# Two attention blocks, one with routed experts, one with spiking feed-forward

A Trainium2 kernel in raw Bass, and a series of changes to it. Each change is traced through the code, then its result is given.

The kernel runs two layers over eight groups of two sequences, each layer in its own block with one program per engine and hand-written semaphores. In the second layer every engine steps through `beside(g, p)`: the attention of group g, the front of group g + 1 and the tails of groups g - 1 to g - 3 are interleaved by slot, 40 slots to a turn. Most matrix products use high and low float16 parts; many of their PSUM banks are handed round by `Banks`, which counts fills and reads, and other buffers by `Signal` counters and plain semaphores. Sync moves data through `beside` in its own fixed order, and gpsimd does the power and spike counting. No scheduler reorders anything, so the slot order on each queue and the semaphore counts decide whether all engines can advance.

## The inputs

The reference program's inputs, by name, type and shape:

~~~text
x: float32 [16, 256, 256]
ctx_1024: float32 [16, 256, 256]
g_xattn: float32 [2]
g_ffn: float32 [2]
L0_xattn_Wq: float32 [256, 256]
L0_xattn_Wk: float32 [256, 256]
L0_xattn_Wv: float32 [256, 256]
L0_ffn_gate_w: float32 [32, 256]
L0_ffn_e_bias: float32 [32]
L0_ffn_up_w: float32 [32, 128, 256]
L0_ffn_down_w: float32 [32, 256, 128]
L0_ffn_shared_up_w: float32 [512, 256]
L0_ffn_shared_down_w: float32 [256, 512]
L1_xattn_wq: float32 [256, 256]
L1_xattn_bq: float32 [256]
L1_xattn_wk: float32 [256, 256]
L1_xattn_bk: float32 [256]
L1_xattn_wv: float32 [256, 256]
L1_xattn_bv: float32 [256]
L1_xattn_wo: float32 [256, 256]
L1_xattn_bo: float32 [256]
L1_ffn_W_fc: float32 [1024, 256]
L1_ffn_W_proj: float32 [256, 1024]
~~~

## The kernel

This version passes the check below. Parts that the changes do not touch are left out, as marked.

~~~python
from contextlib import ExitStack
import numpy as np
import concourse.bass as bass
from concourse import mybir
F32 = mybir.dt.float32
F16 = mybir.dt.float16
ALU = mybir.AluOpType
ACT = mybir.ActivationFunctionType
AX_X = mybir.AxisListType.X
P = 128
NB, SEQ, D = 16, 256, 256
DT = D // P
PAIR = 2
T = PAIR * SEQ
TT = T // P
GROUPS = NB // PAIR
EXPERTS, SHARED = 32, 4
CHUNKS = EXPERTS + SHARED
FC = 8
TOP_GROUPS, TOP_K = 4, 6
EXPERT_GROUPS = 8
ROUTED_SCALE = 2.5
HEADS, HD = 16, 16
STEPS, BETA, THRESHOLD = 5, 0.9, 1.0
EPS = 1e-5
SX = 16.0
SW = 256.0
SR = 8.0
SV = 16.0
SM = 16.0
SF = 1.0 / 16.0
BIG = 1.0e30
WEIGHTS = {}
# ... lines 34 to 39 left out
STAGES = 3
# ... lines 41 to 44 left out
ROUNDS = (7, 2)
STAGE = tuple(-(-c // (r * STAGES)) for c, r in zip(_cols, ROUNDS))
WCOLS = tuple(n * r * STAGES for n, r in zip(STAGE, ROUNDS))
CONSTS = {}
CCOLS = 0
# ... lines 50 to 53 left out
HEAD = 4
class Signal:
    def __init__(self, sem, events):
        self.sem = sem
        self.events = list(events)
    def at(self, g, event):
        return HEAD + g * len(self.events) + self.events.index(event) + 1
def wait(eng, sem, value):
    if not isinstance(value, int) or value > 0:
        eng.wait_ge(sem, value)
class Banks:
    def __init__(self, banks, full, read, steps):
        self.banks, self.full, self.read, self.steps = banks, full, read, list(steps)
    def bank(self, step):
        return self.banks[self.steps.index(step) % len(self.banks)]
    def reader(self, step):
        return self.read[self.steps.index(step) % len(self.banks)]
    def full_at(self, g, step):
        return g * len(self.steps) + self.steps.index(step) + 1
    def read_at(self, g, step, done=1):
        k, n = self.steps.index(step), len(self.banks)
        return HEAD + g * len(range(k % n, len(self.steps), n)) + k // n + done
    def wait_free(self, eng, g, step):
        wait(eng, self.reader(step), self.read_at(g, step, 0))
    def wait_full(self, eng, g, step):
        eng.wait_ge(self.full, self.full_at(g, step))
    def wait_read(self, eng, g, step):
        eng.wait_ge(self.reader(step), self.read_at(g, step))
def constants():
    c = np.zeros((P, CCOLS), np.float32)
    def put(name, a):
        o, n = CONSTS[name]
        c[:a.shape[0], o:o + n] = a.reshape(a.shape[0], n)
# ... lines 87 to 108 left out
def build(nc, x, ctx, gates, weights0, weights1, consts, ebias, bqk, bv, bo, x_mid, den_mid, out):
    with ExitStack() as whole:
        sem = lambda name: whole.enter_context(nc.semaphore(name))
        psum = [whole.enter_context(nc.psum_tensor(f"bank{b}", [P, 512], F32)) for b in range(8)]
        def sb(name, shape, dt=F32, to=whole):
            return to.enter_context(nc.sbuf_tensor(name, shape, dt))
# ... lines 115 to 125 left out
        def const(name):
            o, n = CONSTS[name]
            return table[:, o:o + n]
# ... lines 129 to 132 left out
        def weight(part, name, start, n):
            layer, at, _ = WEIGHTS[name]
            return part[layer][:, at + start:at + start + n]
# ... lines 136 to 146 left out
            def _(sp):
                for t, src in ((table[:, :], consts), (bias_qk[:, :], bqk),
                               (bias_e[:, :], ebias.partition_broadcast(P)),
                               (bias_v[:, :], bv.partition_broadcast(P)),
                               (bias_o[:, :], bo.partition_broadcast(P)),
                               (gate_in[:, :], gates.partition_broadcast(P))):
                    sp.dma_start(t, src).then_inc(consts_in, 16)
                for s in range(STAGES):
                    sp.dma_start(stage[:, s, 0:STAGE[0]], weights0[:, s * STAGE[0]:(s + 1) * STAGE[0]]) \
                      .then_inc(loaded[s], 16)
                for k, src, before, rounds in packs:
                    n = STAGE[k]
                    with sp.Fori(1 if k == 0 else 0, rounds) as i:
                        for s in range(STAGES):
                            sp.wait_ge(split, (i + before) * STAGES + s - STAGES + 1)
                            sp.dma_start(stage[:, s, 0:n], src[:, bass.ds(i * (STAGES * n) + s * n, n)]) \
                              .then_inc(loaded[s], 16)
            @block.scalar
            def _(act):
                act.wait_ge(consts_in, 6 * 16)
                nc.scalar.activation(tanh_g[:, :], gate_in[:, :], ACT.Tanh).then_inc(tanh_done, 1)
                for k, _, before, rounds in packs:
                    n = STAGE[k]
                    with act.Fori(0, rounds) as i:
                        for s in range(STAGES):
                            act.wait_ge(loaded[s], (i + before) * 16 + 16)
                            nc.scalar.activation(w_hi[k][:, bass.ds(i * (STAGES * n) + s * n, n)], stage[:, s, 0:n],
                                                 ACT.Copy, scale=SW).then_inc(rounded, 1)
            @block.vector
            def _(dve):
                nc.vector.memset(minus_half[:, :], -0.5).then_inc(setup_done, 1)
                dve.wait_ge(consts_in, 6 * 16)
                nc.vector.tensor_copy(pick16[:, :], const("pick")).then_inc(setup_done, 1)
                dve.wait_ge(tanh_done, 1)
                for k, undo in enumerate((1 / SV, 1 / SW, 1.0, 1 / STEPS)):
                    nc.vector.tensor_scalar(step_of[:, k:k + 1], tanh_g[:, k:k + 1], undo, None, ALU.mult) \
                      .then_inc(setup_done, 1)
                for k, _, before, rounds in packs:
                    n = STAGE[k]
                    with dve.Fori(0, rounds) as i:
                        for s in range(STAGES):
                            dve.wait_ge(rounded, (i + before) * STAGES + s + 1)
                            cols = bass.ds(i * (STAGES * n) + s * n, n)
                            nc.vector.scalar_tensor_tensor(out=w_lo[k][:, cols], in0=stage[:, s, 0:n], scalar=SW,
                                                           in1=w_hi[k][:, cols], op0=ALU.mult, op1=ALU.subtract) \
                              .then_inc(split, 1)
        def parts3(a_hi, a_lo, b_hi, b_lo):
            return ((a_hi, b_hi), (a_hi, b_lo), (a_lo, b_hi))
# ... lines 195 to 213 left out
        with ExitStack() as first:
# ... lines 215 to 254 left out
            FILL = {"ctx0": 0, "ctx1": 0, "k0": 2, "k1": 3, "v0": 4, "v1": 5, "x0": 7, "x1": 7, "q0": 9, "q1": 10,
# ... lines 256 to 279 left out
            def previous(sig, g, k):
                return HEAD + g * len(sig.events) + k + 1
# ... lines 282 to 374 left out
                def high(step, hi, scale):
                    yield FILL[step]
                    ring.wait_full(act, g, step)
                    nc.scalar.activation(hi, ring.bank(step)[:, :], ACT.Copy, scale=scale).then_inc(hi_done.sem, 1)
# ... lines 379 to 419 left out
            def low_of_bank(dve, rg, sig, g, step, key, hi, lo, scale, cols=slice(None), rows=slice(None)):
                dve.wait_ge(sig.sem, sig.at(g, key))
                nc.vector.scalar_tensor_tensor(out=lo, in0=rg.bank(step)[rows, cols], scalar=scale, in1=hi,
                                               op0=ALU.mult, op1=ALU.subtract).then_inc(rg.reader(step), 1)
            def attend_dve(dve, i, j):
                p, g = j, 2 * i + j
                def low(step, hi, lo, scale):
                    yield FILL[step]
                    low_of_bank(dve, ring, hi_done, g, step, step, hi, lo, scale)
# ... lines 429 to 495 left out
            def router(dve, g):
                V = nc.vector
                def done(ins):
                    dve.drain()
# ... lines 500 to 547 left out
                def power(k):
                    pool.wait_ge(norm.sem, norm.at(g, f"var{k}"))
                    nc.gpsimd.tensor_tensor(rstd[:, :], var_eps[:, :], minus_half[:, :], ALU.pow) \
                      .then_inc(rsqrt.sem, 1)
# ... lines 552 to 565 left out
            def experts_pe(pe, i, j):
                p, g = j, 2 * i + j
                def up(e):
                    wait(pe, relu_done.sem, previous(relu_done, g, e - 2))
                    product(pe, hbank[e % 2][:, :],
                            [(weight(w_hi, "up", (e * DT + dt) * P, P), weight(w_lo, "up", (e * DT + dt) * P, P),
                              xf_hi[p][:, dt, :], xf_lo[p][:, dt, :]) for dt in range(DT)]).then_inc(up_done.sem, 1)
                def spread(e):
                    wait(pe, gated_done.sem, previous(gated_done, g, e - 1))
                    pe.matmul(cbank[:, :], pick16[0:96, e:e + 1].to_broadcast([96, P]), comb_t[p][:, :],
                              start=True, stop=True).then_inc(cb_done.sem, 1)
                def down(e):
                    pe.wait_ge(hid_lo_done.sem, hid_lo_done.at(g, e))
                    if e == 0:
                        wait(pe, x_done.sem, previous(x_done, g, -1))
                    for tt in range(TT):
                        hi, lo = (h[:, e % 3, tt * P:(tt + 1) * P] for h in (hid_hi, hid_lo))
# ... lines 583 to 600 left out
            def experts_act(act, i, j):
                g = 2 * i + j
                for e in range(CHUNKS + 1):
                    if e < CHUNKS:
                        act.wait_ge(up_done.sem, up_done.at(g, e))
                        wait(act, hid_done.sem, previous(hid_done, g, e - 2))
                        nc.scalar.activation(relu[:, e % 2, :], hbank[e % 2][:, :], ACT.Relu, scale=1 / (SX * SW)) \
                          .then_inc(relu_done.sem, 1)
                    if e >= 1:
                        act.wait_ge(hid_done.sem, hid_done.at(g, e - 1))
                        wait(act, down_done.sem, previous(down_done, g, e - 4))
                        nc.scalar.activation(hid_hi[:, (e - 1) % 3, :], hid[:, (e - 1) % 3, :], ACT.Copy) \
                          .then_inc(hid_hi_done.sem, 1)
                    yield
            def experts_dve(dve, i, j):
                p, g = j, 2 * i + j
                for e in range(CHUNKS + 1):
                    if e < EXPERTS:
                        dve.wait_ge(relu_done.sem, relu_done.at(g, e))
                        dve.wait_ge(cb_done.sem, cb_done.at(g, e))
                        wait(dve, hid_done.sem, previous(hid_done, g, e - 2))
                        nc.vector.tensor_tensor(gated[:, e % 2, :], relu[:, e % 2, :], cbank[:, :], ALU.mult) \
                          .then_inc(gated_done.sem, 1)
# ... lines 624 to 634 left out
            def experts_pool(pool, i, j):
                g = 2 * i + j
                for e in range(CHUNKS):
                    if e < EXPERTS:
                        pool.wait_ge(gated_done.sem, gated_done.at(g, e))
                    else:
                        pool.wait_ge(relu_done.sem, relu_done.at(g, e))
                    wait(pool, hid_lo_done.sem, previous(hid_lo_done, g, e - 3))
                    by = gated if e < EXPERTS else relu
                    nc.gpsimd.tensor_tensor(hid[:, e % 3, :], relu[:, e % 2, :], by[:, e % 2, :], ALU.mult) \
                      .then_inc(hid_done.sem, 1)
                    yield
            def experts_sp(sp, i, j):
                g = 2 * i + j
                sp.wait_ge(x_done.sem, x_done.at(g, 1))
                sp.dma_start(x_mid[g], x_tok[j][:, :, :]).then_inc(x_out[j], 16)
            def both(eng, attend, experts):
                for _ in attend(eng, 0, 0):
# ... lines 653 to 660 left out
            def _(sp):
                attend_sp(sp, 0, 0)
                attend_sp(sp, 0, 1)
                with sp.Fori(0, GROUPS // 2 - 1) as i:
                    for j in range(2):
                        experts_sp(sp, i, j)
                        attend_sp(sp, i + 1, j)
                for j in range(2):
                    experts_sp(sp, GROUPS // 2 - 1, j)
                for j in range(2):
                    sp.wait_ge(x_out[j], 16 * (GROUPS // 2))
            @block.tensor
            def _(pe):
                pe.wait_ge(preset, 1)
                both(pe, attend_pe, experts_pe)
            @block.scalar
            def _(act):
                both(act, attend_act, experts_act)
            @block.vector
            def _(dve):
                for p in range(2):
                    nc.vector.memset(comb_t[p][64:96, :], 0.0)
                nc.vector.memset(g_pad[:, :, EXPERT_GROUPS:], BIG)
                nc.vector.memset(e_pad[:, :, EXPERTS:], BIG).then_inc(preset, 1)
                dve.wait_ge(preset, 1)
                both(dve, attend_dve, experts_dve)
            @block.gpsimd
            def _(pool):
                for s in (norm, rsqrt, hi_done, lo_done, turned, combined, up_done, relu_done, cb_done, gated_done,
                          hid_done, hid_hi_done, hid_lo_done, down_done, x_done):
                    pool.sem_inc(s.sem, HEAD)
                for s in ring.read:
                    pool.sem_inc(s, HEAD)
                both(pool, attend_pool, experts_pool)
        layer0.close()
        with ExitStack() as second:
# ... lines 697 to 712 left out
            NPR = 4
# ... lines 714 to 720 left out
            proj = sb("proj", [P, 2, D], to=second)
            xf_hi, xf_lo = (sb(f"xf1_{n}", [P, DT, T], F16, second) for n in ("hi", "lo"))
            relu = sb("relu1", [P, 2, T], to=second)
            hid = sb("hid1", [P, 2, T], to=second)
            hid_hi, hid_lo = (sb(f"hid1_{n}", [P, 2, T], F16, second) for n in ("hi", "lo"))
            drive, leak, spike, spikes = (sb(n, [P, TT * D], to=second) for n in ("drive", "leak", "spike", "spikes"))
            mem = [sb(f"mem{k}", [P, TT * D], to=second) for k in range(2)]
            acc, ubank = psum[0:2], psum[2]
            heads = range(HEADS)
            ROW = HEADS + 4
            SLOTS = PAIR * ROW
            MAX = tuple(b * ROW for b in range(PAIR))
            TURN = tuple(b * ROW + HEADS for b in range(PAIR))
            MIX_LAG = 2
            firsts = Banks(psum[3:5], sem("b_first_full"), [sem(f"b_first_read{b}") for b in range(2)],
                           [s for b in range(PAIR) for s in (*(f"{b}max{h}" for h in heads), f"{b}turn")])
            seconds = Banks(psum[5:6], sem("b_second_full"), [sem("b_second_read")],
                            [f"{b}exp{h}" for b in range(PAIR) for h in heads])
            FRONT = {s: 2 + 2 * n for n, s in enumerate(("ctx0", "ctx1", "k0", "k1", "x0", "x1", "q0", "q1", "v0", "v1"))}
            front = Banks(psum[6:7], sem("b_front_full"), [sem("b_front_read")], list(FRONT))
            MIXED = tuple((b + 2) * ROW for b in range(PAIR))
            DIVIDE = (MIXED[0] + 5, MIXED[1] + 6)
            WO = (DIVIDE[1] - 1, DIVIDE[1] + 3)
            NORM, F_AT, UP_AT, UP_STEP, DOWN_LAG = WO[1] + 2, WO[1] + 5, WO[1] + 8, 4, 6
            DRIVE_AT = UP_AT + UP_STEP * (FC - 1) + DOWN_LAG + 1
            FIRE_STEP = 3
            def fire_slot(k, c):
                return DRIVE_AT + 4 + FIRE_STEP * (2 * (k - 2) + c) // 2
            FIRED_AT = fire_slot(STEPS, 1) + 2
            tail = Banks(psum[7:8], sem("b_tail_full"), [sem("b_tail_read")],
                         ["wo0", "wo1", "f0", "f1"] + [f"up{f}" for f in range(FC)])
            TAIL_TURNS = (FIRED_AT + 1) // SLOTS
            x_in, ctx_in, res_in, x_out = (sem(f"b_{n}") for n in ("x_in", "ctx_in", "res_in", "x_out"))
            norm = Signal(sem("b_norm"), ["var0", "xn0"])
            norm_f = Signal(sem("b_norm_f"), ["var0", "xn0"])
            rsqrt, rsqrt_f = Signal(sem("b_rsqrt"), ["0"]), Signal(sem("b_rsqrt_f"), ["0"])
            front_hi = Signal(sem("b_front_hi"), ["ctx0", "ctx1", "k0", "k1", "x0", "x1", "q0", "q1"])
            front_lo = Signal(sem("b_front_lo"), ["k0", "k1", "q0", "q1"])
            values = Signal(sem("b_values"), range(TT))
            stacked = [sem(f"b_stacked{b}") for b in range(PAIR)]
            STACKED = 6 * 16
# ... lines 762 to 786 left out
            block = second.enter_context(nc.Block())
            def exists(g, first=0):
                return not isinstance(g, int) or first <= g < GROUPS
            def groups(eng, front_of, attention_of, tail_of):
                def beside(g, p):
                    sides = [tail_of(eng, g - turn, (p + turn) % 2, turn)
                             for turn in range(TAIL_TURNS, 0, -1) if exists(g - turn)]
                    if exists(g + 1):
                        sides.append(front_of(eng, g + 1, 1 - p))
                    run(attention_of(eng, g, p), *sides)
                run(iter(()), front_of(eng, 0, 0))
                for g in range(TAIL_TURNS):
                    beside(g, g % 2)
                with eng.Fori(0, (GROUPS - 1 - TAIL_TURNS) // 2) as i:
                    for k in range(TAIL_TURNS, TAIL_TURNS + 2):
                        beside(i * 2 + k, k % 2)
                for g in range(GROUPS - 1, GROUPS + TAIL_TURNS):
                    beside(g, g % 2)
            def in_turn(turn, steps):
                for slot, work, *args in sorted(steps, key=lambda s: s[0]):
                    if slot // SLOTS == turn:
                        yield slot % SLOTS
                        work(*args)
            def load(sp, g):
                sp.dma_start(ctx_tok[:, :, :], ctx[g]).then_inc(ctx_in, 16)
                sp.dma_start(x_tok[:, :, :], x_mid[g]).then_inc(x_in, 16)
            def stack(sp, g, p, b):
                for stack, first_tile, roles in ((k_stack, 0, (qk_hi, qk_hi, qk_lo)), (q_stack, 2, (qk_hi, qk_lo, qk_hi))):
# ... lines 815 to 817 left out
            def stack_max(sp, g, b):
                firsts.wait_read(sp, g, f"{b}turn")
                sp.dma_start(q_stack[b][96:97, :, :], max_hi[:, :]).then_inc(max_stacked, 16)
                sp.dma_start(q_stack[b][97:98, :, :], max_lo[:, :]).then_inc(max_stacked, 16)
            def invert(sp, g, b):
                n = g * PAIR + b + 1
                sp.wait_ge(mix_read.sem, mix_read.at(g, f"{b}1"))
                sp.dma_start(den[:, :], mixed[HD:HD + 97:32, :, :]).then_inc(den_in, 16)
                sp.wait_ge(inverted.sem, inverted.at(g, b))
                sp.dma_start(den_mid[b].rearrange("c (r k) -> (c r) k", k=den.shape[1]), den_inv[:, :]).then_inc(den_saved, 16)
                sp.wait_ge(den_saved, 16 * n)
                for c in range(4):
                    sp.dma_start(inverse[32 * c:32 * c + 32, :, :].rearrange("p n q -> p (n q)"),
                                 den_mid[b, c].partition_broadcast(32)).then_inc(inverse_in, 16)
            @block.sync
            def _(sp):
                load(sp, 0)
                sp.wait_ge(preset, 1 + PAIR)
                def stacks(g, p, b):
                    sp.wait_ge(front_lo.sem, front_lo.at(g, "q1"))
                    if exists(g - 1):
                        sp.sem_inc(passed, 1)
                        seconds.wait_full(sp, g - 1, f"{b}exp{HEADS - 1}")
                    stack(sp, g, p, b)
                def beside(g, p):
                    if exists(g - 1):
                        stack_max(sp, g - 1, 0)
                    if exists(g + 1):
                        sp.wait_ge(norm.sem, norm.at(g, "xn0"))
                        sp.sem_inc(passed, 1)
                        front.wait_full(sp, g, "ctx1")
                        load(sp, g + 1)
                    if exists(g - 2):
                        invert(sp, g - 2, 1)
                    if exists(g):
                        stacks(g, p, 0)
                    if exists(g - 1):
                        stack_max(sp, g - 1, 1)
                        invert(sp, g - 1, 0)
                    if exists(g):
                        stacks(g, p, 1)
                for g in range(TAIL_TURNS):
                    beside(g, g % 2)
                with sp.Fori(0, (GROUPS - 1 - TAIL_TURNS) // 2) as i:
                    for k in range(TAIL_TURNS, TAIL_TURNS + 2):
                        beside(i * 2 + k, k % 2)
                for g in range(GROUPS - 1, GROUPS + 3):
                    beside(g, g % 2)
                sp.wait_ge(x_out, HEAD + 16 * GROUPS)
            def front_pe(pe, g, p):
                def fill(step):
                    front.wait_free(pe, g, step)
                    return front.bank(step)
# ... lines 871 to 900 left out
            def attention_pe(pe, g, p):
                def maxima(b, h):
                    if h == 0:
                        pe.wait_ge(stacked[b], (g + 1) * STACKED)
                    firsts.wait_free(pe, g, f"{b}max{h}")
                    bank = firsts.bank(f"{b}max{h}")
                    for qt in range(2):
                        mm = pe.matmul(bank[:, qt * SEQ:(qt + 1) * SEQ], q_stack[b][0:96, h, qt * P:(qt + 1) * P],
                                       k_stack[b][0:96, h, :], start=True, stop=True)
                    mm.then_inc(firsts.full, 1)
                def turn(b):
                    for h in (HEADS - 2, HEADS - 1):
                        firsts.wait_read(pe, g, f"{b}max{h}")
                    bank = firsts.bank(f"{b}turn")
                    for qt in range(2):
                        mm = pe.transpose(bank[0:HEADS, qt * P:(qt + 1) * P], row_max[:, qt, :], ident)
                    mm.then_inc(firsts.full, 1)
                def scores(g, b, h):
                    if h == 0:
                        pe.wait_ge(max_stacked, (g * PAIR + b + 1) * 32)
                    seconds.wait_free(pe, g, f"{b}exp{h}")
                    bank = seconds.bank(f"{b}exp{h}")
                    for kt in range(2):
                        mm = pe.matmul(bank[:, kt * SEQ:(kt + 1) * SEQ], k_stack[b][0:98, h, kt * P:(kt + 1) * P],
                                       q_stack[b][0:98, h, :], start=True, stop=True)
                    mm.then_inc(seconds.full, 1)
                def mix(g, p, b, h):
                    n, half, c = h // 8, (h // 4) % 2, h % 4
                    if h == 0:
                        pe.wait_ge(values.sem, values.at(g, 2 * b + 1))
                    if h % 8 == 0:
                        pe.wait_ge(mix_read.sem, mix_read.at(g, f"{b}{n}") - 1)
                    seconds.wait_read(pe, g, f"{b}exp{h}")
                    for kt in range(2):
                        mm = pe.matmul(ubank[32 * c:32 * c + 32, half * SEQ:(half + 1) * SEQ],
# ... lines 936 to 958 left out
            def tail_pe(pe, g, p, turn):
                def turn_f(dt):
                    if dt == 0:
                        pe.wait_ge(norm_f.sem, norm_f.at(g, "xn0"))
                    tail.wait_free(pe, g, f"f{dt}")
                    transposes(pe, tail.bank(f"f{dt}"), xn, dt).then_inc(tail.full, 1)
# ... lines 965 to 973 left out
                    for tt in range(TT):
                        hi, lo = (h[:, f % 2, tt * P:(tt + 1) * P] for h in (hid_hi, hid_lo))
                        for n, (a, b) in enumerate(parts3(hi, lo, weight(w_hi, "proj", f * D, D),
                                                          weight(w_lo, "proj", f * D, D))):
                            mm = pe.matmul(acc[tt // 2][:, (tt % 2) * D:(tt % 2 + 1) * D], a, b,
                                           start=f == 0 and n == 0 and tt % 2 == 0,
                                           stop=f == FC - 1 and n == 2, skip_group_check=True)
                    mm.then_inc(down_done.sem, 1)
                yield from in_turn(turn, [(WO[b], project_out, pe, g, b) for b in range(PAIR)]
                                   + [(F_AT + 2 * dt, turn_f, dt) for dt in range(DT)]
                                   + [(UP_AT + UP_STEP * f, up, f) for f in range(FC)]
                                   + [(UP_AT + UP_STEP * f + DOWN_LAG, down, f) for f in range(FC)])
            @block.tensor
            def _(pe):
                pe.wait_ge(preset, 1 + PAIR)
                groups(pe, front_pe, attention_pe, tail_pe)
            def front_act(act, g, p):
                def high(step, hi):
                    yield FRONT[step]
                    front.wait_full(act, g, step)
                    nc.scalar.activation(hi, front.bank(step)[:, :], ACT.Copy, scale=SX).then_inc(front_hi.sem, 1)
                def biased(first, s, n):
                    for m in range(2):
                        yield FRONT[f"{s}{m}"]
                        front.wait_full(act, g, f"{s}{m}")
                        nc.scalar.activation(qk[:, m, :], front.bank(f"{s}{m}")[:, :], ACT.Identity,
                                             bias=bias_qk[:, n + m:n + m + 1], scale=1 / (SX * SW)) \
                          .then_inc(front.reader(f"{s}{m}"), 1)
                        front.wait_read(act, g, f"{s}{m}")
                        if s == "k":
                            for st in stacked:
                                wait(act, st, (g - 1) * STACKED)
                        nc.scalar.activation(qk_hi[p][:, first + m, :], qk[:, m, :], ACT.Copy).then_inc(front_hi.sem, 1)
                for dt in range(DT):
                    yield from high(f"ctx{dt}", ct_hi[:, dt, :])
                yield from biased(0, "k", 2)
                for dt in range(DT):
                    yield from high(f"x{dt}", xt_hi[:, dt, :])
                yield from biased(2, "q", 0)
            def attention_act(act, g, p):
# ... lines 1014 to 1017 left out
                for s in range(SLOTS):
                    b, h = divmod(s, ROW)
                    gb, bb = (g, 0) if b == 1 else (g - 1, 1)
                    if exists(gb):
# ... lines 1022 to 1024 left out
                        if h in heads:
                            seconds.wait_full(act, gb, f"{bb}exp{h}")
                            act.wait_ge(mixing.sem, mixing.at(gb, f"{bb}head{h}") - NPR)
                            nc.scalar.activation(prob[:, h % NPR, :, :], seconds.bank(f"{bb}exp{h}")[:, :],
                                                 ACT.Exp, scale=float(HD) ** -0.5) \
                              .then_inc(seconds.reader(f"{bb}exp{h}"), 1)
                    if exists(g) and h == HEADS:
                        firsts.wait_full(act, g, f"{b}turn")
                        wait(act, max_stacked, (g * PAIR + b) * 32)
                        nc.scalar.activation(max_hi[:, :], firsts.bank(f"{b}turn")[0:HEADS, 0:SEQ], ACT.Copy,
                                             scale=-1 / SM).then_inc(max_high.sem, 1)
                    yield
            def tail_act(act, g, p, turn):
                def high_att(b):
                    act.wait_ge(att_done.sem, att_done.at(g, b))
                    nc.scalar.activation(att_hi[:, :, :], att[:, :, :], ACT.Copy).then_inc(att_high.sem, 1)
                def high_f(dt):
                    tail.wait_full(act, g, f"f{dt}")
                    nc.scalar.activation(xf_hi[:, dt, :], tail.bank(f"f{dt}")[:, :], ACT.Copy, scale=SX) \
# ... lines 1044 to 1049 left out
                def high(f):
                    act.wait_ge(hid_done.sem, hid_done.at(g, f))
                    act.wait_ge(down_done.sem, down_done.at(g, f) - 2)
                    nc.scalar.activation(hid_hi[:, f % 2, :], hid[:, f % 2, :], ACT.Copy).then_inc(hid_hi_done.sem, 1)
                def drive_out():
                    act.wait_ge(down_done.sem, down_done.at(g, FC - 1))
                    act.wait_ge(fired.sem, fired.at(g, 0) - 1)
                    for n in range(2):
                        nc.scalar.activation(drive[:, n * 2 * D:(n + 1) * 2 * D], acc[n][:, :], ACT.Copy,
                                             scale=1 / (SW * SF)).then_inc(driven.sem, 1)
                def square(f):
                    tail.wait_read(act, g, f"up{f}")
                    act.wait_ge(hid_lo_done.sem, hid_lo_done.at(g, f) - 2)
                    nc.scalar.activation(hid[:, f % 2, :], relu[:, f % 2, :], ACT.Square).then_inc(hid_done.sem, 1)
                def load_x():
                    wait(act, x_out, HEAD + 16 * (g - 1))
                    act.dma_start(x_res[p][:, :, :], x_mid[g]).then_inc(res_in, 16)
                def store_x():
                    act.wait_ge(fired.sem, fired.at(g, 0))
                    act.dma_start(out[g], x_res[p][:, :, :]).then_inc(x_out, 16)
                yield from in_turn(turn, [(WO[0] - 3, load_x), (FIRED_AT + 1, store_x)]
                                   + [(DIVIDE[b], high_att, b) for b in range(PAIR)]
                                   + [(F_AT + 2 * dt, high_f, dt) for dt in range(DT)]
                                   + [(UP_AT + UP_STEP * f, rectify, f) for f in range(FC)]
                                   + [(UP_AT + UP_STEP * f + 1, square, f) for f in range(FC)]
                                   + [(UP_AT + UP_STEP * f + 2, high, f) for f in range(FC)]
                                   + [(DRIVE_AT, drive_out)])
            @block.scalar
            def _(act):
                groups(act, front_act, attention_act, tail_act)
            V = nc.vector
            def front_dve(dve, g, p):
                def low(step, hi, lo):
                    yield FRONT[step] + 1
                    low_of_bank(dve, front, front_hi, g, step, step, hi, lo, SX)
                def low_qk(first, s):
                    for m in range(2):
                        yield FRONT[f"{s}{m}"] + 1
                        dve.wait_ge(front_hi.sem, front_hi.at(g, f"{s}{m}"))
                        V.tensor_tensor(qk_lo[p][:, first + m, :], qk[:, m, :], qk_hi[p][:, first + m, :], ALU.subtract) \
                         .then_inc(front_lo.sem, 1)
                for dt in range(DT):
                    yield from low(f"ctx{dt}", ct_hi[:, dt, :], ct_lo[:, dt, :])
                yield FRONT["k0"]
                dve.wait_ge(x_in, 16 * (g + 1))
                moments_of(dve, norm, x_tok)
                yield from low_qk(0, "k")
                yield FRONT["k1"] + 1
                normalise(dve, norm, 0, rsqrt, g, x_tok)
                for dt in range(DT):
                    yield from low(f"x{dt}", xt_hi[:, dt, :], xt_lo[:, dt, :])
                yield from low_qk(2, "q")
                for n in range(2):
                    yield FRONT[f"v{n}"] + 1
                    front.wait_full(dve, g, f"v{n}")
                    if n == 0:
                        wait(dve, mixing.sem, mixing.at(g - 2, f"1head{HEADS - 1}"))
                    for half in range(2):
                        ins = V.scalar_tensor_tensor(
                            out=v_one[p][:, 2 * n + half, :, 0:HD],
                            in0=front.bank(f"v{n}")[:, half * D:(half + 1) * D].rearrange("p (h d) -> p h d", h=HEADS),
                            scalar=1 / (SX * SW), in1=bias_v[:, :].rearrange("p (h d) -> p h d", h=HEADS),
                            op0=ALU.mult, op1=ALU.add).then_inc(values.sem, 1)
                    dve.wait_ge(values.sem, values.at(g, 2 * n + 1))
                    dve.sem_inc(front.reader(f"v{n}"), 1)
            def attention_dve(dve, g, p):
                for s in range(SLOTS):
                    b, h = divmod(s, ROW)
                    if exists(g) and h in heads:
                        firsts.wait_full(dve, g, f"{b}max{h}")
                        V.tensor_reduce(row_max[:, :, h], firsts.bank(f"{b}max{h}")[:, :].rearrange("p (q k) -> p q k", q=2),
                                        AX_X, ALU.max).then_inc(firsts.reader(f"{b}max{h}"), 1)
                    if exists(g) and h == HEADS:
                        low_of_bank(dve, firsts, max_high, g, f"{b}turn", f"{b}max", max_hi[:, :], max_lo[:, :],
                                    -1 / SM, cols=slice(0, SEQ), rows=slice(0, HEADS))
                    yield
            def tail_dve(dve, g, p, turn):
                xs = x_res[p][:, :, :].rearrange("p t d -> p (t d)")
                def invert(b):
                    dve.wait_ge(den_in, 16 * (g * PAIR + b + 1))
                    V.reciprocal(den_inv[:, :], den[:, :]).then_inc(inverted.sem, 1)
                def divide(b):
                    dve.wait_ge(inverse_in, 64 * (g * PAIR + b + 1))
                    dve.wait_ge(att_low.sem, att_low.at(g, b) - 1)
                    V.tensor_tensor(att[:, :, :], mixed[:, :, :], inverse[:, :, :], ALU.mult).then_inc(att_done.sem, 1)
                def low_att(b):
                    dve.wait_ge(att_high.sem, att_high.at(g, b))
                    V.tensor_tensor(att_lo[:, :, :].rearrange("p n q -> p (n q)"), att[:, :, :].rearrange("p n q -> p (n q)"),
                                    att_hi[:, :, :].rearrange("p n q -> p (n q)"), ALU.subtract).then_inc(att_low.sem, 1)
                def add_attention(b):
                    tail.wait_full(dve, g, f"wo{b}")
                    V.scalar_tensor_tensor(out=proj[:, :, :], in0=tail.bank(f"wo{b}")[:, :].rearrange("p (q d) -> p q d", q=2),
# ... lines 1142 to 1144 left out
                    if b == 0:
                        dve.wait_ge(res_in, 16 * (g + 1))
                    rows = x_res[p][:, 2 * b:2 * b + 2, :]
                    V.scalar_tensor_tensor(out=rows, in0=proj[:, :, :], scalar=step_of[:, 2:3], in1=rows,
                                           op0=ALU.mult, op1=ALU.add).then_inc(x_mixed.sem, 1)
                def moments_f():
                    dve.wait_ge(x_mixed.sem, x_mixed.at(g, 1))
                    moments_of(dve, norm_f, x_res[p])
                def low_f(dt):
                    low_of_bank(dve, tail, tail_hi, g, f"f{dt}", f"f{dt}", xf_hi[:, dt, :], xf_lo[:, dt, :], SX)
                def low_hid(f):
# ... lines 1156 to 1168 left out
                    if k > 3:
                        dve.wait_ge(counted.sem, counted.at(g, (k - 2, c)))
                    V.scalar_tensor_tensor(out=mem[k % 2][:, cols], in0=before[:, cols], scalar=THRESHOLD,
                                           in1=leak[:, cols], op0=ALU.is_gt, op1=ALU.subtract, reverse1=True) \
                     .then_inc(potential.sem, 1)
                def add_spikes():
                    dve.wait_ge(counted.sem, counted.at(g, (STEPS, 1)))
                    V.scalar_tensor_tensor(out=xs, in0=spikes[:, :], scalar=step_of[:, 3:4], in1=xs,
                                           op0=ALU.mult, op1=ALU.add).then_inc(fired.sem, 1)
                yield from in_turn(turn, [(WO[b] + 1, add_attention, b) for b in range(PAIR)]
                                   + [(MIXED[b] + b, invert, b) for b in range(PAIR)]
                                   + [(DIVIDE[b], divide, b) for b in range(PAIR)]
                                   + [(DIVIDE[b] + 1, low_att, b) for b in range(PAIR)]
                                   + [(NORM, moments_f), (NORM + 1, normalise, dve, norm_f, 0, rsqrt_f, g, x_res[p])]
                                   + [(F_AT + 2 * dt + 1, low_f, dt) for dt in range(DT)]
                                   + [(UP_AT + UP_STEP * f + 3, low_hid, f) for f in range(FC)]
                                   + [(fire_slot(k, c), integrate, k, c) for k in range(2, STEPS + 1) for c in range(2)]
                                   + [(FIRED_AT, add_spikes)])
            @block.vector
            def _(dve):
                for t in k_stack:
                    V.memset(t[:, :, :].bitcast(F32), 0.0)
                dve.drain()
                for t in k_stack:
                    V.memset(t[96:98, :, :], SM)
                for t in v_one:
                    ins = V.memset(t[:, :, :, HD:], 1.0)
                ins.then_inc(preset, 1)
                groups(dve, front_dve, attention_dve, tail_dve)
            def power(pool, sig, rs, g):
                pool.wait_ge(sig.sem, sig.at(g, "var0"))
                nc.gpsimd.tensor_tensor(rstd[:, :], var_eps[:, :], minus_half[:, :], ALU.pow).then_inc(rs.sem, 1)
            def front_pool(pool, g, p):
                yield FRONT["k0"]
                power(pool, norm, rsqrt, g)
            def tail_pool(pool, g, p, turn):
                def count(k, c):
                    cols = slice(c * 2 * D, (c + 1) * 2 * D)
                    if k == 1:
                        pool.wait_ge(driven.sem, driven.at(g, c))
                        pool.sem_inc(pool_passed, 1)
                        pool.wait_ge(fired.sem, fired.at(g, 0) - 1)
                        pool.sem_inc(pool_passed, 1)
                        nc.gpsimd.tensor_scalar(spikes[:, cols], drive[:, cols], THRESHOLD, None, ALU.is_gt) \
# ... lines 1213 to 1223 left out
                yield from in_turn(turn, [(NORM, power, pool, norm_f, rsqrt_f, g)]
                                   + [(DRIVE_AT + 1, count, 1, c) for c in range(2)]
                                   + [(fire_slot(k, c), count, k, c) for k in range(2, STEPS + 1) for c in range(2)])
            @block.gpsimd
            def _(pool):
                for s in heads_start:
                    pool.sem_inc(s.sem, HEAD)
                for s in (*firsts.read, *seconds.read, *front.read, *tail.read, x_out):
                    pool.sem_inc(s, HEAD)
                for t in q_stack:
                    nc.gpsimd.memset(t[:, :, :].bitcast(F32), 0.0).then_inc(preset, 1)
                groups(pool, front_pool, lambda pool, g, p: iter(range(SLOTS)), tail_pool)
def kernel(**inputs):
    import concourse.bacc as _bacc
    from concourse.bass_utils import run_bass_kernel_spmd as _run
    a = {k: np.asarray(v) for k, v in inputs.items()}
    def tokens(v):
        return np.ascontiguousarray(v.reshape(GROUPS, TT, P, D).transpose(0, 2, 1, 3))
    def rows(w, cols=None):
        w = w if cols is None else w[:, cols]
        return w.reshape(DT, P, -1).transpose(1, 0, 2).reshape(P, -1)
    def up(w):
        return w.reshape(-1, P, DT, P).transpose(3, 0, 2, 1).reshape(P, -1)
    def down(w):
        return w.reshape(D, -1, P).transpose(2, 1, 0).reshape(P, -1)
# ... lines 1249 to 1273 left out
    aps = [nc.dram_tensor(k, v.shape, F32, kind="ExternalInput").ap() for k, v in arrays.items()]
    x_mid = nc.dram_tensor("x_mid", (GROUPS, P, TT, D), F32, kind="Internal").ap()
    out = nc.dram_tensor("out_x", (GROUPS, P, TT, D), F32, kind="ExternalOutput").ap()
    den_mid = nc.dram_tensor("den_mid", (PAIR, 4, 4 * SEQ), F32, kind="Internal").ap()
# ... lines 1278 to 1282 left out
~~~

## The check

Each version is built for the chip and then run in the instruction-level simulator with its race detector on. The run must end, and the outputs must be finite and agree with the reference within bounds. A version can fail by a data race (a PSUM bank conflict among them), a semaphore race, a deadlock, NaN or inf, wrong values, a read of memory that it has not written, or a refusal by the build. The simulator fills memory that was never written with NaN and refuses most reads of bytes that still belong to an earlier tile.

## Change 1, to the kernel above

This one passes the check and is taken as given; a later change starts from it.

~~~diff
--- before.py
+++ after.py
@@ -745,11 +745,11 @@
             DRIVE_AT = UP_AT + UP_STEP * (FC - 1) + DOWN_LAG + 1
             FIRE_STEP = 3
             def fire_slot(k, c):
-                return DRIVE_AT + 4 + FIRE_STEP * (2 * (k - 2) + c) // 2
-            FIRED_AT = fire_slot(STEPS, 1) + 2
+                return DRIVE_AT + 1 + FIRE_STEP * (2 * (k - 2) + c) // 2
+            FIRED_AT = DRIVE_AT + 1 + FIRE_STEP * STEPS
             tail = Banks(psum[7:8], sem("b_tail_full"), [sem("b_tail_read")],
                          ["wo0", "wo1", "f0", "f1"] + [f"up{f}" for f in range(FC)])
-            TAIL_TURNS = (FIRED_AT + 1) // SLOTS
+            TAIL_TURNS = FIRED_AT // SLOTS
             x_in, ctx_in, res_in, x_out = (sem(f"b_{n}") for n in ("x_in", "ctx_in", "res_in", "x_out"))
             norm = Signal(sem("b_norm"), ["var0", "xn0"])
             norm_f = Signal(sem("b_norm_f"), ["var0", "xn0"])
@@ -831,8 +831,8 @@
                                  den_mid[b, c].partition_broadcast(32)).then_inc(inverse_in, 16)
             @block.sync
             def _(sp):
+                sp.wait_ge(preset, 1)
                 load(sp, 0)
-                sp.wait_ge(preset, 1 + PAIR)
                 def stacks(g, p, b):
                     sp.wait_ge(front_lo.sem, front_lo.at(g, "q1"))
                     if exists(g - 1):
@@ -842,6 +842,9 @@
                 def beside(g, p):
                     if exists(g - 1):
                         stack_max(sp, g - 1, 0)
+                    if exists(g - 2):
+                        wait(sp, x_out, HEAD + 16 * (g - 3))
+                        sp.dma_start(x_res[p][:, :, :], x_mid[g - 2]).then_inc(res_in, 16)
                     if exists(g + 1):
                         sp.wait_ge(norm.sem, norm.at(g, "xn0"))
                         sp.sem_inc(passed, 1)
@@ -856,6 +859,9 @@
                         invert(sp, g - 1, 0)
                     if exists(g):
                         stacks(g, p, 1)
+                    if exists(g - 3):
+                        sp.wait_ge(fired.sem, fired.at(g - 3, 0))
+                        sp.dma_start(out[g - 3], x_res[1 - p][:, :, :]).then_inc(x_out, 16)
                 for g in range(TAIL_TURNS):
                     beside(g, g % 2)
                 with sp.Fori(0, (GROUPS - 1 - TAIL_TURNS) // 2) as i:
@@ -980,12 +986,12 @@
                                            stop=f == FC - 1 and n == 2, skip_group_check=True)
                     mm.then_inc(down_done.sem, 1)
                 yield from in_turn(turn, [(WO[b], project_out, pe, g, b) for b in range(PAIR)]
-                                   + [(F_AT + 2 * dt, turn_f, dt) for dt in range(DT)]
+                                   + [(F_AT + dt, turn_f, dt) for dt in range(DT)]
                                    + [(UP_AT + UP_STEP * f, up, f) for f in range(FC)]
                                    + [(UP_AT + UP_STEP * f + DOWN_LAG, down, f) for f in range(FC)])
             @block.tensor
             def _(pe):
-                pe.wait_ge(preset, 1 + PAIR)
+                pe.wait_ge(preset, 1)
                 groups(pe, front_pe, attention_pe, tail_pe)
             def front_act(act, g, p):
                 def high(step, hi):
@@ -1061,14 +1067,7 @@
                     tail.wait_read(act, g, f"up{f}")
                     act.wait_ge(hid_lo_done.sem, hid_lo_done.at(g, f) - 2)
                     nc.scalar.activation(hid[:, f % 2, :], relu[:, f % 2, :], ACT.Square).then_inc(hid_done.sem, 1)
-                def load_x():
-                    wait(act, x_out, HEAD + 16 * (g - 1))
-                    act.dma_start(x_res[p][:, :, :], x_mid[g]).then_inc(res_in, 16)
-                def store_x():
-                    act.wait_ge(fired.sem, fired.at(g, 0))
-                    act.dma_start(out[g], x_res[p][:, :, :]).then_inc(x_out, 16)
-                yield from in_turn(turn, [(WO[0] - 3, load_x), (FIRED_AT + 1, store_x)]
-                                   + [(DIVIDE[b], high_att, b) for b in range(PAIR)]
+                yield from in_turn(turn, [(DIVIDE[b], high_att, b) for b in range(PAIR)]
                                    + [(F_AT + 2 * dt, high_f, dt) for dt in range(DT)]
                                    + [(UP_AT + UP_STEP * f, rectify, f) for f in range(FC)]
                                    + [(UP_AT + UP_STEP * f + 1, square, f) for f in range(FC)]
@@ -1080,7 +1079,7 @@
             V = nc.vector
             def front_dve(dve, g, p):
                 def low(step, hi, lo):
-                    yield FRONT[step] + 1
+                    yield FRONT[step]
                     low_of_bank(dve, front, front_hi, g, step, step, hi, lo, SX)
                 def low_qk(first, s):
                     for m in range(2):
@@ -1186,13 +1185,13 @@
                                    + [(FIRED_AT, add_spikes)])
             @block.vector
             def _(dve):
-                for t in k_stack:
+                for t in (*q_stack, *k_stack):
                     V.memset(t[:, :, :].bitcast(F32), 0.0)
                 dve.drain()
                 for t in k_stack:
                     V.memset(t[96:98, :, :], SM)
                 for t in v_one:
-                    ins = V.memset(t[:, :, :, HD:], 1.0)
+                    ins = V.memset(t[:, :, :, :], 1.0)
                 ins.then_inc(preset, 1)
                 groups(dve, front_dve, attention_dve, tail_dve)
             def power(pool, sig, rs, g):
@@ -1230,8 +1229,6 @@
                     pool.sem_inc(s.sem, HEAD)
                 for s in (*firsts.read, *seconds.read, *front.read, *tail.read, x_out):
                     pool.sem_inc(s, HEAD)
-                for t in q_stack:
-                    nc.gpsimd.memset(t[:, :, :].bitcast(F32), 0.0).then_inc(preset, 1)
                 groups(pool, front_pool, lambda pool, g, p: iter(range(SLOTS)), tail_pool)
 def kernel(**inputs):
     import concourse.bacc as _bacc
~~~

## Change 2, on top of change 1

~~~diff
--- before.py
+++ after.py
@@ -986,7 +986,7 @@
                                            stop=f == FC - 1 and n == 2, skip_group_check=True)
                     mm.then_inc(down_done.sem, 1)
                 yield from in_turn(turn, [(WO[b], project_out, pe, g, b) for b in range(PAIR)]
-                                   + [(F_AT + dt, turn_f, dt) for dt in range(DT)]
+                                   + [(F_AT + 2 * dt, turn_f, dt) for dt in range(DT)]
                                    + [(UP_AT + UP_STEP * f, up, f) for f in range(FC)]
                                    + [(UP_AT + UP_STEP * f + DOWN_LAG, down, f) for f in range(FC)])
             @block.tensor
@@ -1079,7 +1079,7 @@
             V = nc.vector
             def front_dve(dve, g, p):
                 def low(step, hi, lo):
-                    yield FRONT[step]
+                    yield FRONT[step] + 1
                     low_of_bank(dve, front, front_hi, g, step, step, hi, lo, SX)
                 def low_qk(first, s):
                     for m in range(2):
~~~

The change puts turn_f back at F_AT + 2 * dt on the tensor engine and low back one slot after FRONT[step] on the vector engine. Two things are to be checked: whether each front bank read by low is released before the fill that waits for it without a cycle of waits, and whether turn_f(1) still precedes the up steps that take the same tail bank.

`front` has one bank and ten steps, so `wait_free` for step k asks for `HEAD` + 10g + k reads, the last being the read of the step before. `FRONT` gives ctx0, ctx1 and k0 the slots 2, 4 and 6, and x0, x1 and q0 the slots 10, 12 and 14. DVE's `low` now releases the bank in slots 3, 5, 11 and 13, each one slot ahead of the next step. It waits for `front_hi`, which ACT's `high` raises in slots 2, 4, 10 and 12 after waiting only for `front.full`. The waits run fill, `high`, `low`, next fill in slot order, so they form no circle.

`tail` also has one bank, and its list runs f0, f1, up0. PE has `turn_f(0)` at 74, `turn_f(1)` at 76 and `up(0)` at 77. `turn_f(1)` needs the read of f0, made by `low_f(0)` at 75 after `high_f(0)` at 74. `high_f(1)` at 76 and `low_f(1)` at 77 need only `turn_f(1)` from PE, which is already issued, so `up(0)` finds the bank in list order.

Verdict: it passes the check.

Result: the version passed the check.

## Change 3, on top of change 2

~~~diff
--- before.py
+++ after.py
@@ -745,8 +745,8 @@
             DRIVE_AT = UP_AT + UP_STEP * (FC - 1) + DOWN_LAG + 1
             FIRE_STEP = 3
             def fire_slot(k, c):
-                return DRIVE_AT + 1 + FIRE_STEP * (2 * (k - 2) + c) // 2
-            FIRED_AT = DRIVE_AT + 1 + FIRE_STEP * STEPS
+                return DRIVE_AT + 4 + FIRE_STEP * (2 * (k - 2) + c) // 2
+            FIRED_AT = fire_slot(STEPS, 1) + 2
             tail = Banks(psum[7:8], sem("b_tail_full"), [sem("b_tail_read")],
                          ["wo0", "wo1", "f0", "f1"] + [f"up{f}" for f in range(FC)])
             TAIL_TURNS = FIRED_AT // SLOTS
@@ -831,8 +831,8 @@
                                  den_mid[b, c].partition_broadcast(32)).then_inc(inverse_in, 16)
             @block.sync
             def _(sp):
-                sp.wait_ge(preset, 1)
                 load(sp, 0)
+                sp.wait_ge(preset, 1 + PAIR)
                 def stacks(g, p, b):
                     sp.wait_ge(front_lo.sem, front_lo.at(g, "q1"))
                     if exists(g - 1):
@@ -991,7 +991,7 @@
                                    + [(UP_AT + UP_STEP * f + DOWN_LAG, down, f) for f in range(FC)])
             @block.tensor
             def _(pe):
-                pe.wait_ge(preset, 1)
+                pe.wait_ge(preset, 1 + PAIR)
                 groups(pe, front_pe, attention_pe, tail_pe)
             def front_act(act, g, p):
                 def high(step, hi):
@@ -1083,7 +1083,7 @@
                     low_of_bank(dve, front, front_hi, g, step, step, hi, lo, SX)
                 def low_qk(first, s):
                     for m in range(2):
-                        yield FRONT[f"{s}{m}"] + 1
+                        yield FRONT[f"{s}{m}"]
                         dve.wait_ge(front_hi.sem, front_hi.at(g, f"{s}{m}"))
                         V.tensor_tensor(qk_lo[p][:, first + m, :], qk[:, m, :], qk_hi[p][:, first + m, :], ALU.subtract) \
                          .then_inc(front_lo.sem, 1)
@@ -1185,13 +1185,13 @@
                                    + [(FIRED_AT, add_spikes)])
             @block.vector
             def _(dve):
-                for t in (*q_stack, *k_stack):
+                for t in k_stack:
                     V.memset(t[:, :, :].bitcast(F32), 0.0)
                 dve.drain()
                 for t in k_stack:
                     V.memset(t[96:98, :, :], SM)
                 for t in v_one:
-                    ins = V.memset(t[:, :, :, :], 1.0)
+                    ins = V.memset(t[:, :, :, HD:], 1.0)
                 ins.then_inc(preset, 1)
                 groups(dve, front_dve, attention_dve, tail_dve)
             def power(pool, sig, rs, g):
@@ -1229,6 +1229,8 @@
                     pool.sem_inc(s.sem, HEAD)
                 for s in (*firsts.read, *seconds.read, *front.read, *tail.read, x_out):
                     pool.sem_inc(s, HEAD)
+                for t in q_stack:
+                    nc.gpsimd.memset(t[:, :, :].bitcast(F32), 0.0).then_inc(preset, 1)
                 groups(pool, front_pool, lambda pool, g, p: iter(range(SLOTS)), tail_pool)
 def kernel(**inputs):
     import concourse.bacc as _bacc
~~~

The change restores the later firing slots, the gpsimd zeroing of q_stack and the 1 + PAIR preset waits, and runs low_qk in its FRONT slot. Two things are to be checked: whether sync's wait on fired at the end of beside can be met before later steps need sync, and whether low_qk's earlier wait on front_hi leaves DVE, ACT and PE free of a cycle of waits.

`fire_slot(STEPS, 1)` is 112 + 4 + 10 = 126, `FIRED_AT` is 128 and `TAIL_TURNS` is 3. `add_spikes` of group g - 3 is thus in slot 8 of DVE's `beside(g)`, two slots after the last `count` and `integrate`. Sync waits for it behind `stacks(g, p, 1)`. Its next steps are `stack_max` of batch 0, needed by the scores that ACT's exps wait for from slot 20, and the next `x_res` load, needed by `add_attention(0)` at 66, slot 26. Slot 8 depends on neither, so the wait on `fired` ends first.

`low_qk` now stands in slots 6, 8, 14 and 16, where ACT's `biased` raises `front_hi`. `biased` waits for the PE fill, for its own read, and, for k, for `stacked` at `(g - 1) * STACKED`, which covers stacks up to group g - 2. The fill waits for the preceding read: for k0 that is `low` of ctx1 in slot 5, for q0 `low` of x1 in slot 13. None needs the `low_qk` of its own slot, so there is no circle.

`preset` receives one increment from DVE and two from gpsimd; both waits ask for `1 + PAIR` = 3, all of them.

Verdict: it passes the check.

Result: the version passed the check.

## Change 4, to the kernel above

~~~diff
--- before.py
+++ after.py
@@ -1080,11 +1080,11 @@
             V = nc.vector
             def front_dve(dve, g, p):
                 def low(step, hi, lo):
-                    yield FRONT[step] + 1
+                    yield FRONT[step]
                     low_of_bank(dve, front, front_hi, g, step, step, hi, lo, SX)
                 def low_qk(first, s):
                     for m in range(2):
-                        yield FRONT[f"{s}{m}"] + 1
+                        yield FRONT[f"{s}{m}"]
                         dve.wait_ge(front_hi.sem, front_hi.at(g, f"{s}{m}"))
                         V.tensor_tensor(qk_lo[p][:, first + m, :], qk[:, m, :], qk_hi[p][:, first + m, :], ALU.subtract) \
                          .then_inc(front_lo.sem, 1)
~~~

The change makes the vector engine run low and low_qk in the slot of their front step instead of one slot later. Two things are to be checked: whether DVE's earlier wait on front_hi depends on no scalar or tensor work that itself needs a later DVE instruction, and whether qk and the front bank are still read by DVE before ACT or PE overwrites them.

DVE's `low` moves to slots 2, 4, 10 and 12, and `low_qk` to 6, 8, 14 and 16. In those slots ACT runs `high` and `biased`, which wait for `front.full`; for k, `biased` also waits for `stacked` at `(g - 1) * STACKED`, the stacks of group g - 2 and earlier. PE's fill of step k waits for `HEAD` + 10g + k reads, all of earlier steps, the nearest of them at least two slots back, or one slot back for v1. `normalise` keeps slot 9, ahead of x0 in slot 10. Each slot therefore runs PE, ACT, DVE, and neither of the first two needs the DVE front step of that slot.

The `front` bank's reader for ctx and x is raised by `low_of_bank` itself, after DVE has read the bank, so the next fill cannot come earlier. `low_qk` reads `qk` and `qk_hi[p]`, not the bank. ACT rewrites `qk[:, 0, :]` for q0 after the q0 fill, which needs the read by `low` of x1 in slot 12, queued behind `low_qk` for k0 and k1. The next group's k0 fill needs `low` of ctx1, queued behind `low_qk` for q1. Both reads of `qk` precede its overwrites.

Verdict: it passes the check.

Result: the version passed the check.

## Change 5, to the kernel above

~~~diff
--- before.py
+++ after.py
@@ -727,7 +727,7 @@
             mem = [sb(f"mem{k}", [P, TT * D], to=second) for k in range(2)]
             acc, ubank = psum[0:2], psum[2]
             heads = range(HEADS)
-            ROW = HEADS + 4
+            ROW = HEADS + 5
             SLOTS = PAIR * ROW
             MAX = tuple(b * ROW for b in range(PAIR))
             TURN = tuple(b * ROW + HEADS for b in range(PAIR))
@@ -741,7 +741,7 @@
             MIXED = tuple((b + 2) * ROW for b in range(PAIR))
             DIVIDE = (MIXED[0] + 5, MIXED[1] + 6)
             WO = (DIVIDE[1] - 1, DIVIDE[1] + 3)
-            NORM, F_AT, UP_AT, UP_STEP, DOWN_LAG = WO[1] + 2, WO[1] + 5, WO[1] + 8, 4, 6
+            NORM, F_AT, UP_AT, UP_STEP, DOWN_LAG = WO[1] + 2, WO[1] + 5, WO[1] + 9, 4, 6
             DRIVE_AT = UP_AT + UP_STEP * (FC - 1) + DOWN_LAG + 1
             FIRE_STEP = 3
             def fire_slot(k, c):
@@ -1068,7 +1068,7 @@
                     act.wait_ge(fired.sem, fired.at(g, 0))
                     act.dma_start(out[g], x_res[p][:, :, :]).then_inc(x_out, 16)
                 yield from in_turn(turn, [(WO[0] - 3, load_x), (FIRED_AT + 1, store_x)]
-                                   + [(DIVIDE[b], high_att, b) for b in range(PAIR)]
+                                   + [(DIVIDE[b] + 1, high_att, b) for b in range(PAIR)]
                                    + [(F_AT + 2 * dt, high_f, dt) for dt in range(DT)]
                                    + [(UP_AT + UP_STEP * f, rectify, f) for f in range(FC)]
                                    + [(UP_AT + UP_STEP * f + 1, square, f) for f in range(FC)]
@@ -1084,7 +1084,7 @@
                     low_of_bank(dve, front, front_hi, g, step, step, hi, lo, SX)
                 def low_qk(first, s):
                     for m in range(2):
-                        yield FRONT[f"{s}{m}"] + 1
+                        yield FRONT[f"{s}{m}"]
                         dve.wait_ge(front_hi.sem, front_hi.at(g, f"{s}{m}"))
                         V.tensor_tensor(qk_lo[p][:, first + m, :], qk[:, m, :], qk_hi[p][:, first + m, :], ALU.subtract) \
                          .then_inc(front_lo.sem, 1)
@@ -1100,7 +1100,7 @@
                     yield from low(f"x{dt}", xt_hi[:, dt, :], xt_lo[:, dt, :])
                 yield from low_qk(2, "q")
                 for n in range(2):
-                    yield FRONT[f"v{n}"] + 1
+                    yield FRONT[f"v{n}"]
                     front.wait_full(dve, g, f"v{n}")
                     if n == 0:
                         wait(dve, mixing.sem, mixing.at(g - 2, f"1head{HEADS - 1}"))
@@ -1178,7 +1178,7 @@
                 yield from in_turn(turn, [(WO[b] + 1, add_attention, b) for b in range(PAIR)]
                                    + [(MIXED[b] + b, invert, b) for b in range(PAIR)]
                                    + [(DIVIDE[b], divide, b) for b in range(PAIR)]
-                                   + [(DIVIDE[b] + 1, low_att, b) for b in range(PAIR)]
+                                   + [(DIVIDE[b] + 2, low_att, b) for b in range(PAIR)]
                                    + [(NORM, moments_f), (NORM + 1, normalise, dve, norm_f, 0, rsqrt_f, g, x_res[p])]
                                    + [(F_AT + 2 * dt + 1, low_f, dt) for dt in range(DT)]
                                    + [(UP_AT + UP_STEP * f + 3, low_hid, f) for f in range(FC)]
~~~

The change lengthens ROW by one slot, delays UP_AT, high_att and low_att by one more slot, and runs low_qk and the value steps in their own FRONT slots. Two things are to be checked: whether add_attention(0), divide(1), high_att and low_att keep an order that protects att, att_hi and att_lo, and whether the recomputed TAIL_TURNS and slots leave all engines' waits satisfiable.

`ROW` = 21 makes `DIVIDE` (47, 69) and `WO` (68, 72). On DVE `add_attention(0)` and `divide(1)` share 69; `in_turn` sorts by slot alone and the sort is stable, so `add_attention`, listed first, runs first. It waits until wo0 is full, when `project_out(0)` has read `att_hi` and `att_lo`. `high_att(1)` at 70 then waits for `att_done`, and `low_att(1)` at 71 for `att_high`. `divide(1)` waits for `low_att(0)` at 49, itself behind `high_att(0)` at 48, so `att` is protected too.

`UP_AT` is 81, `DRIVE_AT` 116, `FIRED_AT` 132 and `TAIL_TURNS` 133 // 42 = 3, so `Fori` keeps two trips. The single `tail` bank needs up7 of the older group before wo0: up7 at 109 is slot 25 of turn 2, wo0 at 68 is slot 26 of turn 1. `store_x` at 133 is slot 7, ahead of `load_x` at 65, slot 23. `add_spikes` is slot 6, ahead of `drive_out` in slot 32. `low_qk` shares the slot of the ACT step it waits for. Each of these waits looks back or stays within its slot.

Verdict: it passes the check.

Result: the version passed the check.

## Change 6, on top of change 2

~~~diff
--- before.py
+++ after.py
@@ -745,8 +745,8 @@
             DRIVE_AT = UP_AT + UP_STEP * (FC - 1) + DOWN_LAG + 1
             FIRE_STEP = 3
             def fire_slot(k, c):
-                return DRIVE_AT + 1 + FIRE_STEP * (2 * (k - 2) + c) // 2
-            FIRED_AT = DRIVE_AT + 1 + FIRE_STEP * STEPS
+                return DRIVE_AT + 4 + FIRE_STEP * (2 * (k - 2) + c) // 2
+            FIRED_AT = fire_slot(STEPS, 1) + 2
             tail = Banks(psum[7:8], sem("b_tail_full"), [sem("b_tail_read")],
                          ["wo0", "wo1", "f0", "f1"] + [f"up{f}" for f in range(FC)])
             TAIL_TURNS = FIRED_AT // SLOTS
@@ -831,7 +831,6 @@
                                  den_mid[b, c].partition_broadcast(32)).then_inc(inverse_in, 16)
             @block.sync
             def _(sp):
-                sp.wait_ge(preset, 1)
                 load(sp, 0)
                 def stacks(g, p, b):
                     sp.wait_ge(front_lo.sem, front_lo.at(g, "q1"))
@@ -991,7 +990,7 @@
                                    + [(UP_AT + UP_STEP * f + DOWN_LAG, down, f) for f in range(FC)])
             @block.tensor
             def _(pe):
-                pe.wait_ge(preset, 1)
+                pe.wait_ge(preset, 1 + PAIR)
                 groups(pe, front_pe, attention_pe, tail_pe)
             def front_act(act, g, p):
                 def high(step, hi):
@@ -1185,13 +1184,13 @@
                                    + [(FIRED_AT, add_spikes)])
             @block.vector
             def _(dve):
-                for t in (*q_stack, *k_stack):
-                    V.memset(t[:, :, :].bitcast(F32), 0.0)
+                for t in k_stack:
+                    V.memset(t[96:P, :, :].bitcast(F32), 0.0)
                 dve.drain()
                 for t in k_stack:
                     V.memset(t[96:98, :, :], SM)
                 for t in v_one:
-                    ins = V.memset(t[:, :, :, :], 1.0)
+                    ins = V.memset(t[:, :, :, HD:], 1.0)
                 ins.then_inc(preset, 1)
                 groups(dve, front_dve, attention_dve, tail_dve)
             def power(pool, sig, rs, g):
@@ -1229,6 +1228,8 @@
                     pool.sem_inc(s.sem, HEAD)
                 for s in (*firsts.read, *seconds.read, *front.read, *tail.read, x_out):
                     pool.sem_inc(s, HEAD)
+                for t in q_stack:
+                    nc.gpsimd.memset(t[96:P, :, :].bitcast(F32), 0.0).then_inc(preset, 1)
                 groups(pool, front_pool, lambda pool, g, p: iter(range(SLOTS)), tail_pool)
 def kernel(**inputs):
     import concourse.bacc as _bacc
~~~

The change restores the later firing slots, zeroes only rows 96:P of q_stack and k_stack, fills only v_one's HD: columns, and drops sync's preset wait. Two things are to be checked: whether stack's DMAs write every element of rows 0:96 of q_stack and k_stack that the matmuls read, and whether sync's other waits order stack and stack_max after the memsets.

`stack` loops over two stacks with three roles each, and `STACKED = 6 * 16` counts one DMA per role. A role's source is two tiles of 128 partitions by the 256 columns of one sequence: 65536 elements, or 16 heads times `HD` = 16 rows times 256. Three roles supply 48 rows for each head. `maxima` reads `q_stack[b][0:96, h, qt * P:(qt + 1) * P]`, 96 rows, and `k_stack[b][0:96, h, :]`. The other 48 rows got their value only from the memset of the whole tensor, and both memsets now begin at row 96.

The order of sync's work holds. `stacks` waits for `front_lo` of q1, which DVE raises after ACT's `front_hi`, which needs a PE fill, and PE first waits for `preset` at 3: DVE's increment and gpsimd's two. `stack_max` waits for a turn read, later still.

The first place breaks. `layer0.close()` gave back space that the second layer's tensors can take, so `maxima` for batch 0, head 0 of the first group reads `q_stack[0]` rows that were never written and can still belong to layer 0's tiles. On a chip the leftovers in both stacks would enter the scores.

Verdict: it reads memory that it has not written, or goes out of bounds.

Result: the version read memory that it had not written, or went out of bounds.

~~~text
RuntimeError: Attempt to read data for sbuf tensor q_stack0 (id: 90) accessed memory that's potentially conflicting with
  - w0_lo (line 114, 
~~~

## Change 7, on top of change 5

~~~diff
--- before.py
+++ after.py
@@ -1084,7 +1084,7 @@
                     low_of_bank(dve, front, front_hi, g, step, step, hi, lo, SX)
                 def low_qk(first, s):
                     for m in range(2):
-                        yield FRONT[f"{s}{m}"]
+                        yield FRONT[f"{s}{m}"] + 1
                         dve.wait_ge(front_hi.sem, front_hi.at(g, f"{s}{m}"))
                         V.tensor_tensor(qk_lo[p][:, first + m, :], qk[:, m, :], qk_hi[p][:, first + m, :], ALU.subtract) \
                          .then_inc(front_lo.sem, 1)
@@ -1100,7 +1100,7 @@
                     yield from low(f"x{dt}", xt_hi[:, dt, :], xt_lo[:, dt, :])
                 yield from low_qk(2, "q")
                 for n in range(2):
-                    yield FRONT[f"v{n}"]
+                    yield FRONT[f"v{n}"] + 1
                     front.wait_full(dve, g, f"v{n}")
                     if n == 0:
                         wait(dve, mixing.sem, mixing.at(g - 2, f"1head{HEADS - 1}"))
~~~

The change moves low_qk and the value steps in front_dve back to one slot after their FRONT slots, keeping the longer ROW. Two things are to be checked: whether the later front_lo and values increments still come before the sync and tensor steps that wait for them, without a cycle, and whether qk and v_one are neither overwritten before their last read nor read before being written.

`low_qk` for q1 now raises `front_lo` in slot 17 of `beside(g - 1)`, where the front of group g runs. Sync's `stacks(g, p, 0)` waits for that and then for the last batch 0 score of group g - 1, whose exp is in slot 21 + 15 = 36. The value steps are in slots 19 and 21, while `mix` of group g starts only in row 1 of `beside(g)`. Looking back, `low_qk` waits for ACT's slots 6, 8, 14 and 16, and v1's fill for the release in slot 19. On the `tail` bank up7 at 109 is slot 25 and wo0 at 68 is slot 26, so PE keeps list order.

ACT rewrites `qk` for q0 after a fill that needs `low` of x1 in slot 13, queued on DVE behind `low_qk` of k1 in slot 9. The next group's k0 fill needs `low` of ctx1, behind `low_qk` of q1. `v_one[p]` was last used by group g - 2; DVE waits for `mixing` of its `1head15` before writing, and `mix` waits for `values.at(g, 2 * b + 1)`, both halves of its batch.

Verdict: it passes the check.

Result: the version passed the check.
